# A change to a kernel

A Trainium2 kernel in Tile for eight cores. Each change is traced through the code before it is run; then its result is given, and at the end why.

## The kernel

This version passes the check below.

~~~python
from concourse import bass, mybir
from concourse.libnrt import PhysicalAddress, get_dma_mask_from_physical, logical_to_physical_core_id
BF = mybir.dt.bfloat16
F32 = mybir.dt.float32
ALU = mybir.AluOpType
ACT = mybir.ActivationFunctionType
AX = mybir.AxisListType
CORES = ("core_a", "core_b", "hbm")
def input_shard_spec():
    return {
        "x": (CORES, None, None),
        "cond_128": (CORES, None),
        "L0_ffn_base_w": (CORES, None),
        "L0_ffn_A": (CORES, None),
        "L0_ffn_router_w": (CORES, None),
        "L0_ffn_B": (CORES, None, None),
        "L1_ffn_base_W": (CORES, None),
        "L1_ffn_gate_W": (None, CORES),
        "L1_ffn_lora_A": (None, None, CORES),
        "L1_ffn_lora_B": (None, CORES, None),
    }
def kernel(tc, ins, outs):
    nc = tc.nc
    out = outs[0]
    NT = 4
    with (
        nc.allow_low_precision("bf16 activations"),
        nc.allow_non_contiguous_dma("small strided loads"),
        tc.tile_pool(name="const", bufs=1) as cp,
        tc.tile_pool(name="work", bufs=2) as wp,
        tc.tile_pool(name="dr", bufs=2, space=bass.MemoryType.DRAM) as dp,
        tc.tile_pool(name="acc", bufs=4, space=bass.MemoryType.PSUM) as accp,
        tc.tile_pool(name="tp", bufs=2, space=bass.MemoryType.PSUM) as tpp,
        tc.tile_pool(name="sm", bufs=2, space=bass.MemoryType.PSUM) as smp,
    ):
        def acc():
            return accp.tile([128, 512], F32, tag="acc", name="acc")
        def tpb():
            return tpp.tile([128, 1024], BF, tag="tp", name="tpb")
        def sm():
            return smp.tile([128, 512], F32, tag="sm", name="smp")
        def accb():
            return accp.tile([128, 1024], BF, tag="acc", name="accb")
        def ct(shape, dt, name):
            return cp.tile(shape, dt, name=name, tag=name)
        xp = [ct([128, 1032], BF, f"xp{t}") for t in range(NT)]
        cw = ct([64, 144], BF, "cw")
        cwp = ct([64, 23, 16], BF, "cwp")
        nw = cp.tile([128, 1024], BF, name="nw", tag="n2k", bufs=4)
        nar = cp.tile([10, 1024], BF, name="nar", tag="n2k", bufs=4)
        nB = cp.tile([128, 2, 512], BF, name="nB", tag="n2k", bufs=4)
        nW = cp.tile([128, 1024], BF, name="nW", tag="n2k", bufs=4)
        nla = ct([112, 2, 128], BF, "nla")
        ng_ = ct([28, 128], BF, "ng")
        nlb = ct([28, 128, 8], BF, "nlb")
        cnat = ct([8, 128], BF, "cnat")
        ccw = ct([64, 128], BF, "ccw")
        fsb = ct([128, 64], BF, "fsb")
        w0 = ct([128, 128], BF, "w0")
        w1 = ct([128, 128], BF, "w1")
        w2 = ct([128, 8], BF, "w2")
        b0 = ct([128, 1], BF, "b0")
        b1 = ct([128, 1], BF, "b1")
        b2 = ct([8, 8], BF, "b2")
        bk = ct([8, 64], BF, "bk")
        wd2 = ct([128, 4, 2, 64], BF, "wd2")
        bbb = ct([128, 1024], BF, "bbb")
        T = ct([128, 2, 8, 64], BF, "T")
        ident = ct([128, 128], BF, "ident")
        m16 = ct([128, 16], BF, "m16")
        mg8 = ct([128, 8], BF, "mg8")
        sel = ct([8, 4, 2, 64], BF, "sel")
        Sx = [ct([128, 8, 130], BF, f"Sx{t}") for t in range(NT)]
        Hs = [ct([128, 8, 32], BF, f"H{t}") for t in range(2)]
        BD = ct([128, 4, 128], BF, "BD")
        wz = ct([128, 128], BF, "wz")
        dum = ct([1, 8], BF, "dum")
        W1 = ct([128, 8, 1104], BF, "W1")
        W2 = ct([128, 8, 1024], BF, "W2")
        W3 = ct([128, 8, 1532], BF, "W3")
        S1 = ct([128, 1104], BF, "S1")
        S2 = ct([128, 1024], BF, "S2")
        S3 = ct([128, 1532], BF, "S3")
        OG = [ct([128, 7, 1024], BF, f"OG{t}") for t in range(NT)]
        xc = {t: cp.tile([128, 1032], BF, name=f"xc{t}", tag=f"ot{t - 2}") for t in (2, 3)}
        xq = {t: cp.tile([128, 8, 130], BF, name=f"xq{t}", tag=f"ot{t}") for t in (2, 3)}
        xD = {t: dp.tile([8, 128, 130], BF, name=f"xD{t}", tag="xD") for t in (2, 3)}
        st = {}
        E = mybir.EngineType
        with tc.collective(
            replica_groups=[list(range(8))],
            shared_outs=[W1[:], W2[:], W3[:], *[o[:] for o in OG]],
            sems=17,
        ) as cc, tc.manual_schedule(engines={E.PE, E.DVE, E.Activation, E.Pool, E.SP}):
            xf = ins["x"].rearrange("n c l -> (n c) l")
            la = ins["L1_ffn_lora_A"].rearrange("e r d -> (e r) d")
            def ldx(eng, t):
                eng.dma_start(out=xp[t][:, 4:1028], in_=xf[t * 128:(t + 1) * 128, :])
            nc.sync.dma_start(out=nw[:], in_=ins["L0_ffn_base_w"][:, :])
            nc.sync.dma_start(out=nar[0:8, :], in_=ins["L0_ffn_A"][:, :])
            ldx(nc.sync, 0)
            nc.sync.dma_start(out=nar[8:10, :], in_=ins["L0_ffn_router_w"][:, :])
            nc.sync.dma_start(out=cw[:], in_=ins["L0_cond_weight"].rearrange("o c k -> o (c k)"))
            ldx(nc.sync, 1)
            nc.sync.dma_start(
                out=nB[:], in_=ins["L0_ffn_B"].rearrange("e (p i) r -> p e (i r)", i=8))
            nc.sync.dma_start(out=w0[:], in_=ins["L1_cond_W0"][:, :])
            nc.sync.dma_start(out=b0[:], in_=ins["L1_cond_b0"][:].unsqueeze(1))
            nc.sync.dma_start(out=w1[:], in_=ins["L1_cond_W1"][:, :])
            nc.sync.dma_start(out=b1[:], in_=ins["L1_cond_b1"][:].unsqueeze(1))
            nc.gpsimd.memset(ident[:], 0.0)
            nc.gpsimd.affine_select(
                out=ident[:], in_=ident[:], compare_op=ALU.not_equal, fill=1.0, base=0,
                pattern=[[-1, 128]], channel_multiplier=1)
            nc.gpsimd.dma_start(out=cnat[:], in_=ins["cond_128"][:, :])
            nc.gpsimd.dma_start(out=ccw[:], in_=ins["L0_cond_c_weight"][:, :])
            nc.gpsimd.dma_start(out=fsb[:], in_=ins["fside_S_0"][:].partition_broadcast(128))
            nc.vector.memset(wz[:], 0.0)
            nc.vector.memset(dum[:], 0.0)
            nc.vector.memset(cwp[:], 0.0)
            for z in (xp[0], xp[1], xc[2], xc[3]):
                nc.vector.memset(z[:, 0:4], 0.0)
                nc.vector.memset(z[:, 1028:1032], 0.0)
            for t in (2, 3):
                nc.vector.memset(xq[t][:, :, 129:130], 0.0)
            nc.vector.memset(BD[:], 0.0)
            for h in Hs:
                nc.vector.memset(h[:, :, 28:32], 0.0)
            nc.vector.reduce_sum(out=m16[:], in_=ident[:].rearrange("p (g c) -> p c g", c=16), axis=AX.X)
            nc.vector.reduce_sum(out=mg8[:], in_=ident[:].rearrange("p (g c) -> p g c", c=16), axis=AX.X)
            nc.scalar.activation(out=dum[:], in_=dum[:], func=ACT.Gelu)
            pz = sm()
            for i in range(26):
                nc.tensor.matmul(pz[:, 0:128], lhsT=wz[:], rhs=wz[:], start=True, stop=True)
            nwv = nw[:].rearrange("o (j p) -> o p j", p=8)
            narv = nar[:].rearrange("o (j p) -> o p j", p=8)
            S1v = S1[:].rearrange("j (p f) -> j p f", p=8)
            p1 = [accb(), accb()]
            for p in range(8):
                nc.tensor.transpose(p1[p // 4][:, p % 4 * 128:(p % 4 + 1) * 128], nwv[:, 7 - p, :], ident[:])
            p1b = tpb()
            for p in range(8):
                nc.tensor.transpose(p1b[:, p * 10:(p + 1) * 10], narv[:, 7 - p, :], ident[0:10, 0:10])
            nc.scalar.copy(out=S1v[:, 0:4, 0:128], in_=p1[0][:, 0:512].rearrange("j (p f) -> j p f", p=4))
            nc.vector.tensor_copy(out=S1v[:, 4:8, 0:128], in_=p1[1][:, 0:512].rearrange("j (p f) -> j p f", p=4))
            nc.vector.tensor_copy(out=S1v[:, :, 128:138], in_=p1b[:, 0:80].rearrange("j (p f) -> j p f", p=8))
            nc.vector.tensor_copy(out=cwp[:, 7:16, :], in_=cw[:].rearrange("o (c k) -> o k c", k=9))
            for h in range(2):
                lo, hi = h * 552, (h + 1) * 552
                inc = cc.remote_dma_broadcast_einops(
                    W1[:, :, lo:hi], S1[:, lo:hi], remote_sem=cc.sems[h], repeat="R p f -> S p R f")
                cc.wait_inc(cc.sems[h], inc, acquire=[W1[:, :, lo:hi]])
            xg = ins["x"].rearrange("n (g c) l -> c (n g) l", g=4)
            nc.gpsimd.dma_start(out=xc[2][:, 4:1028], in_=xg[:, 16:24, :])
            nB2 = cp.tile([128, 8, 128], BF, name="nB2", tag="n2k", bufs=4)
            nc.gpsimd.tensor_copy(out=nB2[:].rearrange("p i (e r) -> p i e r", e=2),
                                  in_=nB[:].rearrange("p e (i r) -> p i e r", i=8))
            nc.gpsimd.dma_start(out=w2[:], in_=ins["L1_cond_W2"][:, :])
            nc.gpsimd.dma_start(out=b2[:], in_=ins["L1_cond_b2"][:].partition_broadcast(8))
            nc.gpsimd.dma_start(out=bk[:], in_=ins["L1_cond_bias_k"][:, :])
            nc.gpsimd.memset(sel[:], 1.0)
            nc.gpsimd.affine_select(
                out=sel[:], in_=sel[:], compare_op=ALU.is_equal, fill=0.0, base=0,
                pattern=[[-2, 4], [-1, 2], [0, 64]], channel_multiplier=1)
            nc.gpsimd.memset(S3[:, 1276:1532], 0.0)
            def toeplitz():
                pT = tpb()
                for u in range(16):
                    nc.tensor.transpose(
                        pT[:, u * 64:(u + 1) * 64], cwp[:, u:u + 8, :].rearrange("o u c -> o (u c)"), ident[0:64, 0:64])
                nc.scalar.copy(out=T[:].rearrange("p b u o -> p (b u o)"), in_=pT[:])
            def late_loads():
                nc.gpsimd.dma_start(out=bbb[:], in_=ins["L0_ffn_base_b"][:].partition_broadcast(128))
                nc.gpsimd.dma_start(out=xc[3][:, 4:1028], in_=xg[:, 24:32, :])
                for d in range(2):
                    nc.gpsimd.dma_start(
                        out=wd2[:, :, d, :],
                        in_=ins["L1_cond_weight"].rearrange("(h k) o i u -> (k o) h (i u)", k=2))
                nc.gpsimd.dma_start(out=nla[:], in_=la.rearrange("(q p) d -> p q d", q=2))
                nc.gpsimd.dma_start(out=ng_[:], in_=ins["L1_ffn_gate_W"][:, :])
                nc.gpsimd.dma_start(out=nlb[:], in_=ins["L1_ffn_lora_B"][:, :, :])
                regroup(2)
                nc.gpsimd.dma_start(out=nW[:], in_=ins["L1_ffn_base_W"][:, :])
                regroup(3)
                for t in (2, 3):
                    xd = xD[t][:]
                    nc.sync.dma_start(
                        out=Sx[t][:].rearrange("p e j -> p (e j)"),
                        in_=bass.AP(xd.tensor, xd.offset, [[1040, 128], [1, 1040]]))
            def regroup(t):
                nc.gpsimd.tensor_copy(
                    out=xq[t][:, :, 0:129], in_=xc[t][:].rearrange("p (j q) -> p q j", q=8))
                nc.sync.dma_start(out=xD[t][:].rearrange("q p j -> p q j"), in_=xq[t][:])
            def shard2():
                p2 = accb()
                for i in range(8):
                    nc.tensor.transpose(p2[:, i * 128:(i + 1) * 128], nB2[:, i, :], ident[:])
                S2v = S2[:].rearrange("k (o i) -> k i o", i=8)
                p2v = p2[:].rearrange("k (i o) -> k i o", i=8)
                nc.scalar.mul(out=S2v, in_=p2v, mul=0.5)
                inc = cc.remote_dma_broadcast_einops(W2[:], S2[:], remote_sem=cc.sems[2], repeat="R p f -> S p R f")
                cc.wait_inc(cc.sems[2], inc, acquire=[W2[:]])
            def send_w3(k, lo, hi):
                inc = cc.remote_dma_broadcast_einops(
                    W3[:, :, lo:hi], S3[:, lo:hi], remote_sem=cc.sems[k], repeat="R p f -> S p R f")
                cc.wait_inc(cc.sems[k], inc, acquire=[W3[:, :, lo:hi]])
            def shard3a():
                p3 = tpb()
                for c in range(8):
                    nc.tensor.transpose(p3[:, c * 128:(c + 1) * 128], nW[:, c * 128:(c + 1) * 128], ident[:])
                nc.scalar.copy(out=S3[:, 0:1024], in_=p3[:])
                send_w3(3, 0, 1024)
            def shard3b():
                for r in range(8):
                    p = r % 4 * 32
                    nc.scalar.mul(out=S3[p:p + 28, 1276 + r // 4 * 128:1404 + r // 4 * 128], in_=nlb[:, :, r], mul=2.0)
                p3b = tpb()
                for q in range(2):
                    nc.tensor.transpose(p3b[:, q * 112:(q + 1) * 112], nla[:, q, :], ident[0:112, 0:112])
                nc.tensor.transpose(p3b[:, 224:252], ng_[:], ident[0:28, 0:28])
                nc.vector.tensor_copy(out=S3[:, 1024:1276], in_=p3b[:, 0:252])
                send_w3(4, 1024, 1532)
            cT = ct([128, 72], BF, "cT")
            ctxb = ct([128, 8, 64], F32, "ctxb")
            def ctx():
                pc = smp.tile([128, 1024], BF, tag="sm", name="pc")
                nc.tensor.transpose(pc[:, 0:8], cnat[:], ident[0:8, 0:8])
                nc.tensor.transpose(pc[:, 8:72], ccw[:], ident[0:64, 0:64])
                nc.vector.tensor_copy(out=cT[:], in_=pc[:, 0:72])
            def ctx2():
                px = acc()
                for n in range(8):
                    nc.tensor.matmul(px[:, n * 64:(n + 1) * 64], lhsT=cT[:, n:n + 1].broadcast_to([128, 128]), rhs=cT[:, 8:72], start=True, stop=True)
                nc.vector.tensor_tensor(
                    out=ctxb[:], in0=px[:].rearrange("p (n o) -> p n o", n=8),
                    in1=fsb[:].unsqueeze(1).broadcast_to([128, 8, 64]), op=ALU.add)
            def mlp(i):
                w, b = ((w0, b0), (w1, b1))[i]
                h = cT[:, 0:8] if i == 0 else st["h"]
                ph = sm()
                nc.tensor.matmul(ph[:, 0:8], lhsT=w[:], rhs=h, start=True, stop=True)
                hT_ = ct([128, 8], BF, f"hmlp{i}")
                nc.scalar.activation(out=hT_[:], in_=ph[:, 0:8], func=ACT.Gelu, bias=b[:])
                st["h"] = hT_[:]
            def att_l():
                pa = sm()
                nc.tensor.matmul(pa[0:8, 0:8], lhsT=st["h"], rhs=w2[:], start=True, stop=True)
                al = ct([8, 8], F32, "al")
                nc.vector.tensor_tensor(out=al[:], in0=pa[0:8, 0:8], in1=b2[:], op=ALU.add)
                am = ct([8, 1], F32, "am")
                nc.vector.reduce_max(out=am[:], in_=al[:], axis=AX.X)
                nc.vector.tensor_scalar_mul(out=am[:], in0=am[:], scalar1=-1.0)
                ae = ct([8, 8], F32, "ae")
                asum = ct([8, 1], F32, "asum")
                nc.scalar.activation(out=ae[:], in_=al[:], func=ACT.Exp, bias=am[:], accum_out=asum[:])
                st["ae"] = ae, asum
            def att_s():
                ae, asum = st["ae"]
                nc.vector.reciprocal(out=asum[:], in_=asum[:])
                att = ct([8, 8], BF, "att")
                nc.vector.tensor_scalar_mul(out=att[:], in0=ae[:], scalar1=asum[:])
                st["att"] = att
            aggb = ct([128, 8, 64], F32, "aggb")
            attT = ct([8, 8], BF, "attT")
            M = ct([128, 4, 8, 64], BF, "M")
            wT = ct([128, 8, 64], BF, "wT")
            def att_t():
                pt = tpb()
                nc.tensor.transpose(pt[0:8, 0:8], st["att"][:], ident[0:8, 0:8])
                nc.scalar.copy(out=attT[:], in_=pt[0:8, 0:8])
            def att_b():
                ps = sm()
                for c in range(4):
                    nc.tensor.matmul(ps[:, c * 8:(c + 1) * 8], lhsT=sel[:, c, :, :].rearrange("k h o -> k (h o)"),
                                     rhs=st["att"][:], start=True, stop=True)
                pb = tpp.tile([128, 512], F32, tag="tp", name="pb")
                for n in range(8):
                    nc.tensor.matmul(pb[:, n * 64:(n + 1) * 64], lhsT=attT[:, n:n + 1].broadcast_to([8, 128]), rhs=bk[:], start=True, stop=True)
                attb = ct([128, 4, 8], BF, "attb")
                nc.scalar.copy(out=attb[:], in_=ps[:, 0:32].rearrange("p (t k) -> p t k", t=4))
                nc.scalar.copy(out=aggb[:], in_=pb[:].rearrange("p (n o) -> p n o", n=8))
                st["attb"] = attb
            def trans_w():
                pw = sm()
                for h in range(4):
                    nc.tensor.matmul(pw[:, h * 128:(h + 1) * 128],
                                     lhsT=wd2[:, h, :, :].rearrange("p d i -> p (d i)"), rhs=ident[:],
                                     start=True, stop=True)
                nc.vector.tensor_copy(out=wT[:].rearrange("p k o -> p (k o)"), in_=pw[:])
            def mul_w(t):
                nc.gpsimd.tensor_tensor(
                    out=M[:, t, :, :], in0=wT[:], in1=st["attb"][:, t, :].unsqueeze(2).broadcast_to([128, 8, 64]),
                    op=ALU.mult)
            def add_w(i):
                v = slice(2 * i, 2 * i + 2)
                a1 = cp.tile([128, 2, 4, 64], F32, name=f"a1{i}", tag=f"Sx{i}")
                nc.gpsimd.tensor_tensor(out=a1[:], in0=M[:, v, 0:4, :], in1=M[:, v, 4:8, :], op=ALU.add)
                st["a1", i] = a1
            def mix_w():
                a2 = cp.tile([128, 4, 2, 64], F32, name="a2", tag="hT0")
                for i in range(2):
                    a1 = st["a1", i]
                    nc.vector.tensor_tensor(
                        out=a2[:, 2 * i:2 * i + 2, :, :], in0=a1[:, :, 0:2, :], in1=a1[:, :, 2:4, :], op=ALU.add)
                for d in range(2):
                    q = slice(64 * d, 64 * d + 64)
                    nc.vector.tensor_tensor(out=BD[q, :, q], in0=a2[q, :, 0, :], in1=a2[q, :, 1, :], op=ALU.add)
            xb = [xp[t][:, 4:1028] for t in range(NT)]
            def bias_x(t):
                eng = nc.vector if t == 0 else nc.gpsimd
                eng.tensor_tensor(out=xb[t], in0=xb[t], in1=bbb[:], op=ALU.add)
            def copy(fast, dst, src):
                if fast:
                    nc.vector.tensor_copy(out=dst, in_=src)
                else:
                    nc.scalar.copy(out=dst, in_=src)
            hT = [ct([128, 8, 128], BF, f"hT{t}") for t in range(NT)]
            def conv_a(t):
                pq = accb()
                for q in range(8):
                    nc.tensor.transpose(pq[:, q * 128:(q + 1) * 128], xp[t][:, q:q + 1024:8], ident[:])
                xT = wp.tile([128, 8, 8, 16], BF, tag="xT", name="xT")
                pv = pq[:].rearrange("j (q n c) -> j q n c", q=8, n=8)
                xv = xT[:].rearrange("j n q c -> j q n c")
                ed = wp.tile([128, 8, 16], BF, tag="ed", name="ed")
                nc.vector.tensor_tensor(
                    out=ed[:], in0=xp[t][:, 1024:1032].unsqueeze(2).broadcast_to([128, 8, 16]),
                    in1=m16[:].unsqueeze(1).broadcast_to([128, 8, 16]), op=ALU.mult)
                copy(True, xv, pv)
                st["xT", t] = xT
                st["ed", t] = ed
            def conv_b(t):
                xT = st["xT", t]
                pq2 = tpb()
                for n in range(8):
                    nc.tensor.transpose(
                        pq2[:, n * 128:(n + 1) * 128], xT[:, n, :, :].rearrange("j q c -> j (q c)"), ident[:])
                pe = sm()
                nc.tensor.matmul(pe[:, 0:8], lhsT=st["ed", t][:].rearrange("p q c -> p (q c)"), rhs=mg8[:],
                                 start=True, stop=True)
                pv2 = pq2[:].rearrange("p (n j) -> p n j", n=8)
                copy(t == 1, Sx[t][:, :, 0:128], pv2)
                nc.vector.tensor_copy(out=Sx[t][:, :, 128:129], in_=pe[:, 0:8].unsqueeze(2))
            def conv_mm(t):
                for n in range(2):
                    po = acc()
                    for g in range(4):
                        for b in range(2):
                            nc.tensor.matmul(
                                po[:, g * 128:(g + 1) * 128].rearrange("j (p o) -> j p o", p=8),
                                lhsT=Sx[t][:, 4 * n + g, b:b + 128],
                                rhs=T[:, b, :, 16 * g:16 * g + 16], start=(b == 0), stop=(b == 1))
                    nc.vector.tensor_tensor(
                        out=hT[t][:, :, n * 64:(n + 1) * 64].rearrange("j p (g o) -> j g p o", g=4),
                        in0=po[:].rearrange("j (g p o) -> j g p o", g=4, p=8),
                        in1=ctxb[:, 2 * t + n, :].rearrange("j (g o) -> j g o", g=4).unsqueeze(2)
                        .broadcast_to([128, 4, 8, 16]),
                        op=ALU.add)
            W1v = W1[:].rearrange("j r (p f) -> j r p f", p=8)
            x1 = [cp.tile([128, 1024], BF, name=f"x1{t}", tag="n2k", bufs=4) for t in range(NT)]
            yT = [ct([128, 8, 128], BF, f"yT{t}") for t in range(3)]
            ots = [cp.tile([128, 1024], BF, name=f"ot{t}", tag=f"ot{t}") for t in range(NT)]
            def topk_gate(lg, n, eps, out):
                m8 = wp.tile([128, 8], F32, tag="m8", name="m8")
                nc.vector.max(out=m8[:], in_=lg)
                nm = wp.tile([128, 1], F32, tag="nm", name="nm")
                nc.vector.tensor_scalar_mul(out=nm[:], in0=m8[:, 0:1], scalar1=-1.0)
                E = wp.tile([128, n], F32, tag=f"E{n}", name="E")
                Z = wp.tile([128, 1], F32, tag="Z", name="Z")
                Ev = E[:].rearrange("p (a b) -> p a b", b=lg.shape[2]) if len(lg.shape) == 3 else E[:]
                nc.scalar.activation(out=Ev, in_=lg, func=ACT.Exp, bias=nm[:], accum_out=Z[:])
                s = wp.tile([128, 1], F32, tag="s", name="s")
                nc.vector.scalar_tensor_tensor(
                    out=out, in0=lg, scalar=m8[:, 1:2], in1=Ev, op0=ALU.is_ge, op1=ALU.mult, accum_out=s[:])
                if eps:
                    nc.vector.scalar_tensor_tensor(
                        out=s[:], in0=Z[:], scalar=eps, in1=s[:], op0=ALU.mult, op1=ALU.add)
                r = wp.tile([128, 1], F32, tag="r", name="r")
                nc.vector.reciprocal(out=r[:], in_=s[:])
                return r
            def logits0(t):
                ps0 = sm()
                pv = ps0[:, 0:80].rearrange("p (r f) -> p r f", r=8)
                for p in range(8):
                    nc.tensor.matmul(pv, lhsT=hT[t][:, p, :], rhs=W1v[:, :, p, 128:138],
                                     start=(p == 0), stop=(p == 7))
                hid = pv[:, :, 0:8]
                if t < 2:
                    Em = wp.tile([128, 16], F32, tag="Em16", name="Em")
                    r = topk_gate(pv[:, :, 8:10], 16, 1e-6, Em[:].rearrange("p (a b) -> p a b", b=2))
                    hs = wp.tile([128, 64], BF, tag="hs", name="hs")
                    nc.vector.tensor_scalar_mul(
                        out=hs[:].rearrange("p (a b) -> p a b", a=8), in0=hid, scalar1=r[:])
                    P = wp.tile([128, 16, 64], BF, tag="P", name="P")
                    for k in range(2):
                        e8 = slice(8 * k, 8 * k + 8)
                        nc.vector.tensor_tensor(
                            out=P[:, e8, :], in0=hs[:].unsqueeze(1).broadcast_to([128, 8, 64]),
                            in1=Em[:, e8].unsqueeze(2).broadcast_to([128, 8, 64]), op=ALU.mult)
                    st["P", t] = P
                else:
                    hE = wp.tile([128, 144], BF, tag="hE", name="hE")
                    r = topk_gate(pv[:, :, 8:10], 16, 1e-6, hE[:, 128:144].rearrange("p (b a) -> p a b", b=2))
                    for d in range(2):
                        nc.vector.tensor_scalar_mul(
                            out=hE[:, 64 * d:64 * d + 64].rearrange("p (a b) -> p a b", a=8), in0=hid, scalar1=r[:])
                    st["hE", t] = hE
            def spread_p(t):
                hE = st["hE", t]
                pp = tpb()
                nc.tensor.transpose(pp[0:16, 128:256], hE[:, 128:144], ident[:])
                nc.tensor.transpose(pp[:, 0:128], hE[:, 0:128], ident[:])
                eT = wp.tile([16, 128], BF, tag="eT", name="eT")
                nc.vector.tensor_copy(out=eT[:], in_=pp[0:16, 128:256])
                h2 = wp.tile([128, 128], BF, tag="h2", name="h2")
                nc.scalar.copy(out=h2[:], in_=pp[:, 0:128])
                eD = dp.tile([16, 128], BF, tag="eD", name="eD")
                nc.sync.dma_start(out=eD[:], in_=eT[:])
                cb = cp.tile([128, 8, 128], BF, tag="S2" if t == 2 else "S1", name="cb")
                ea = eD[:]
                src = bass.AP(ea.tensor, ea.offset, [[1024, 2], [0, 64], [1, 1024]])
                nc.sync.dma_start(out=cb[:].rearrange("p c m -> p (c m)"), in_=src)
                st["cb", t] = cb, h2
            def mul_p(t):
                cb, h2 = st["cb", t]
                PT = wp.tile([128, 8, 128], BF, tag="PT", name="PT")
                nc.vector.tensor_tensor(
                    out=PT[:], in0=cb[:], in1=h2[:].unsqueeze(1).broadcast_to([128, 8, 128]), op=ALU.mult)
                st["PT", t] = PT
            def base0(t, h, ps):
                if (t, h) not in st:
                    st[t, h] = acc()
                av = st[t, h][:].rearrange("p (r f) -> p r f", r=4)
                for p in ps:
                    nc.tensor.matmul(av, lhsT=hT[t][:, p, :], rhs=W1v[:, 4 * h:4 * h + 4, p, 0:128],
                                     start=(p == 0), stop=False)
            def tr_p(t):
                P = st["P", t]
                pp = tpb()
                for c in range(8):
                    nc.tensor.transpose(pp[:, c * 128:(c + 1) * 128],
                                        P[:, 2 * c:2 * c + 2, :].rearrange("p e r -> p (e r)"), ident[:])
                PT = wp.tile([128, 8, 128], BF, tag="PT", name="PT")
                ppv = pp[:].rearrange("p (c m) -> p c m", c=8)
                for k in range(2):
                    nc.scalar.copy(out=PT[:, 4 * k:4 * k + 4, :], in_=ppv[:, 4 * k:4 * k + 4, :])
                st["PT", t] = PT
            def delta0(t, h):
                PT, a = st["PT", t], st[t, h]
                for c in range(8):
                    nc.tensor.matmul(a[:], lhsT=PT[:, c, :], rhs=W2[:, c, h * 512:(h + 1) * 512],
                                     start=False, stop=(c == 7))
                nc.vector.tensor_tensor(out=x1[t][:, h * 512:(h + 1) * 512], in0=a[:],
                                        in1=xb[t][:, h * 512:(h + 1) * 512], op=ALU.add)
            def cond1(t):
                y = yT[t % 3]
                for h in range(2):
                    py = acc()
                    for c in range(4):
                        d = 4 * h + c
                        nc.tensor.matmul(py[:, c * 128:(c + 1) * 128], lhsT=x1[t][:, d * 128:(d + 1) * 128],
                                         rhs=BD[:, t, :], start=True, stop=True)
                    nc.vector.tensor_tensor(
                        out=y[:, 4 * h:4 * h + 4, :], in0=py[:].rearrange("p (c m) -> p c m", c=4),
                        in1=aggb[:, 2 * t:2 * t + 2, :].rearrange("p n o -> p (n o)").unsqueeze(1)
                        .broadcast_to([128, 4, 128]), op=ALU.add)
            def logits1(t):
                y = yT[t % 3]
                ps1 = sm()
                for c in range(8):
                    nc.tensor.matmul(ps1[:, 0:252], lhsT=y[:, c, :], rhs=W3[:, c, 1024:1276],
                                     start=(c == 0), stop=(c == 7))
                Em = wp.tile([128, 28], F32, tag="Em28", name="Em")
                r = topk_gate(ps1[:, 224:252], 28, 0.0, Em[:])
                H = Hs[t % 2]
                nc.vector.scalar_tensor_tensor(
                    out=H[:, :, 0:28], in0=ps1[:, 0:224].rearrange("p (e r) -> p r e", e=28), scalar=r[:],
                    in1=Em[:].unsqueeze(1).broadcast_to([128, 8, 28]), op0=ALU.mult, op1=ALU.mult)
                st["H", t] = H
            def base1(t, i, w, cs=range(8)):
                n = w // 128
                if ("o", t, i) not in st:
                    st["o", t, i] = acc()
                a = st["o", t, i]
                y = yT[t % 3]
                av = a[:, 0:w].rearrange("p (r f) -> p r f", r=n)
                for c in cs:
                    nc.tensor.matmul(av, lhsT=y[:, c, :], rhs=W3[:, n * i:n * i + n, c * 128:(c + 1) * 128],
                                     start=(c == 0), stop=False)
            def tr_h(t):
                H = st["H", t]
                pp = tpb()
                for q in range(2):
                    nc.tensor.transpose(pp[:, q * 128:(q + 1) * 128],
                                        H[:, 4 * q:4 * q + 4, :].rearrange("p r e -> p (r e)"), ident[:])
                HT = wp.tile([128, 2, 128], BF, tag="HT", name="HT")
                nc.scalar.copy(out=HT[:], in_=pp[:, 0:256].rearrange("p (q m) -> p q m", q=2))
                st["HT", t] = HT
            def lora1(t, i, w):
                n = w // 128
                a, HT = st["o", t, i], st["HT", t]
                av = a[:, 0:w].rearrange("p (r f) -> p r f", r=n)
                for q in range(2):
                    nc.tensor.matmul(
                        av, lhsT=HT[:, q, :], rhs=W3[:, n * i:n * i + n, 1276 + q * 128:1276 + (q + 1) * 128],
                        start=False, stop=(q == 1))
                nc.vector.tensor_tensor(out=ots[t][:, w * i:w * i + w], in0=a[:, 0:w],
                                        in1=x1[t][:, w * i:w * i + w], op=ALU.add)
            def out1(t, i, w):
                base1(t, i, w)
                lora1(t, i, w)
            conv_a(0)
            ctx()
            toeplitz()
            conv_a(1)
            conv_b(0)
            ctx2()
            shard2()
            conv_b(1)
            mlp(0)
            conv_mm(0)
            late_loads()
            mlp(1)
            conv_mm(1)
            base0(0, 0, range(4))
            base0(0, 1, range(4))
            base0(1, 0, range(4))
            att_l()
            base0(1, 1, range(4))
            att_s()
            logits0(0)
            base0(0, 0, range(4, 8))
            logits0(1)
            base0(0, 1, range(4, 8))
            base0(1, 0, range(4, 8))
            tr_p(0)
            att_t()
            base0(1, 1, range(4, 8))
            att_b()
            bias_x(0)
            bias_x(1)
            delta0(0, 0)
            trans_w()
            tr_p(1)
            shard3b()
            for t in range(4):
                mul_w(t)
            delta0(0, 1)
            shard3a()
            add_w(0)
            add_w(1)
            conv_mm(2)
            delta0(1, 0)
            logits0(2)
            delta0(1, 1)
            spread_p(2)
            ldx(nc.sync, 2)
            ldx(nc.sync, 3)
            bias_x(2)
            bias_x(3)
            mix_w()
            conv_mm(3)
            base0(2, 0, range(8))
            base0(2, 1, range(4))
            cond1(0)
            base0(2, 1, range(4, 8))
            cond1(1)
            mul_p(2)
            logits1(0)
            logits1(1)
            delta0(2, 0)
            logits0(3)
            delta0(2, 1)
            base1(0, 0, 512)
            tr_h(0)
            cond1(2)
            spread_p(3)
            lora1(0, 0, 512)
            out1(0, 1, 512)
            base0(3, 0, range(8))
            logits1(2)
            base0(3, 1, range(4))
            tr_h(1)
            base0(3, 1, range(4, 8))
            mul_p(3)
            out1(1, 0, 512)
            out1(1, 1, 512)
            delta0(3, 0)
            tr_h(2)
            out1(2, 0, 256)
            delta0(3, 1)
            out1(2, 1, 256)
            cond1(3)
            out1(2, 2, 256)
            logits1(3)
            out1(2, 3, 256)
            base1(3, 0, 256, range(4))
            tr_h(3)
            base1(3, 0, 256, range(4, 8))
            lora1(3, 0, 256)
            out1(3, 1, 256)
            out1(3, 2, 256)
            out1(3, 3, 256)
            pieces = [(t, 512 * h, 512) for t in range(2) for h in range(2)]
            pieces += [(t, 256 * i, 256) for t in (2, 3) for i in range(4)]
            pieces = [(t, lo, w, cc.sems[5 + k]) for k, (t, lo, w) in enumerate(pieces)]
            ov = out.rearrange("(r t n) c l -> r t (n c) l", r=8, t=NT)
            ovr = out.rearrange("(r t n) c l -> t (n c) r l", r=8, t=NT)
            def phys(arm, rank):
                return logical_to_physical_core_id(arm.logical - arm.logical % 8 + rank, arm.node_id_4)
            for arm in tc.SwitchCoreId([mybir.EngineType.Pool, mybir.EngineType.SP], n=256):
                rank = arm.logical % 8
                root = phys(arm, 0)
                if rank:
                    pa = PhysicalAddress.from_phys(root, node_id=arm.node_id_4)
                    for t, lo, w, sem in pieces:
                        cc.remote_dma(
                            OG[t][:, rank - 1, lo:lo + w], ots[t][:, lo:lo + w], remote_sem=sem,
                            pid=pa.pnc, routing_id=pa.rid,
                            dma_engine_mask=get_dma_mask_from_physical(arm.pa.phys, root))
                else:
                    inc = sum(bin(get_dma_mask_from_physical(phys(arm, r), root)).count("1") for r in range(1, 8))
                    for t, lo, w, sem in pieces:
                        nc.sync.dma_start(out=ov[0, t][:, lo:lo + w], in_=ots[t][:, lo:lo + w])
                        cc.wait_inc(sem, inc, acquire=[OG[t][:, :, lo:lo + w]])
                        nc.sync.dma_start(out=ovr[t][:, 1:8, lo:lo + w], in_=OG[t][:, :, lo:lo + w])
~~~

## The check

Each version is built for the chip and then run in the instruction-level simulator with its race detector on. The run must end, and the outputs must be finite and agree with the reference within bounds. A version can fail by a data race, a semaphore race, a deadlock, NaN or inf, wrong values, a read of memory that it has not written, or a refusal by the build. The simulator fills memory that was never written with NaN and refuses most reads of bytes that still belong to an earlier tile. Tile gives a tile its slot at its first write; tiles of one tag take their slots in the order in which the code first writes them, while other ready work may be reordered; a deadlock over slots is found when the kernel is built. The race detector takes semaphore waits and drains, with what follows from them, as order. Queue order serves between TensorE's matmuls and transposes, except in the row-tile case below; on another engine it does not order a compute instruction's write after an earlier compute instruction's read, whatever the distance. It also counts as data races, when nothing orders them, two engines on one PSUM bank and 32-partition quadrant, reads included; two matmuls from different row tiles of one tiling mode into one bank and quadrant; and two Pool instructions in which different Q7 cores both read or both write the same 16 partitions, the cores being counted from each operand's start partition. A wait on an engine's compute instruction covers its earlier compute instructions. Most reads of SBUF or PSUM bytes last written under another tensor's name are refused, padding included.

## Change 1, to the kernel above

~~~diff
--- before.py
+++ after.py
@@ -96,10 +96,11 @@
             la = ins["L1_ffn_lora_A"].rearrange("e r d -> (e r) d")
             def ldx(eng, t):
                 eng.dma_start(out=xp[t][:, 4:1028], in_=xf[t * 128:(t + 1) * 128, :])
-            nc.sync.dma_start(out=nw[:], in_=ins["L0_ffn_base_w"][:, :])
-            nc.sync.dma_start(out=nar[0:8, :], in_=ins["L0_ffn_A"][:, :])
+            for q in (slice(0, 64), slice(64, 128)):
+                nc.sync.dma_start(out=nw[q, :], in_=ins["L0_ffn_base_w"][q, :])
+            nc.scalar.dma_start(out=nar[0:8, :], in_=ins["L0_ffn_A"][:, :])
+            nc.scalar.dma_start(out=nar[8:10, :], in_=ins["L0_ffn_router_w"][:, :])
             ldx(nc.sync, 0)
-            nc.sync.dma_start(out=nar[8:10, :], in_=ins["L0_ffn_router_w"][:, :])
             nc.sync.dma_start(out=cw[:], in_=ins["L0_cond_weight"].rearrange("o c k -> o (c k)"))
             ldx(nc.sync, 1)
             nc.sync.dma_start(
@@ -136,8 +137,10 @@
             narv = nar[:].rearrange("o (j p) -> o p j", p=8)
             S1v = S1[:].rearrange("j (p f) -> j p f", p=8)
             p1 = [accb(), accb()]
-            for p in range(8):
-                nc.tensor.transpose(p1[p // 4][:, p % 4 * 128:(p % 4 + 1) * 128], nwv[:, 7 - p, :], ident[:])
+            for q in (slice(0, 64), slice(64, 128)):
+                for p in range(8):
+                    nc.tensor.transpose(
+                        p1[p // 4][:, p % 4 * 128 + q.start:p % 4 * 128 + q.stop], nwv[q, 7 - p, :], ident[q, q])
             p1b = tpb()
             for p in range(8):
                 nc.tensor.transpose(p1b[:, p * 10:(p + 1) * 10], narv[:, 7 - p, :], ident[0:10, 0:10])
@@ -510,9 +513,9 @@
                 base1(t, i, w)
                 lora1(t, i, w)
             conv_a(0)
-            ctx()
             toeplitz()
             conv_a(1)
+            ctx()
             conv_b(0)
             ctx2()
             shard2()
~~~

### Trace

1. The hunks in order.
   - Loads: `nw` is filled by two SP DMAs of 64 partitions each. The two `nar` loads (partitions 0:8 and 8:10) move from the SP queue to the Activation queue. Tag `n2k` (4 slots) is touched.
   - Transposes: the eight `nw` transposes with K=128 become sixteen with K=64, over partitions 0:64 and then 64:128. They write the two PSUM tiles of `p1` (tag `acc`, one 2 KiB bank each) and use `ident[q, q]`.
   - Call order: `ctx()` moves from before `toeplitz()` to after `conv_a(1)`. It touches tag `sm`, `cT`, `cnat` and `ccw`.

2. Loads of `nw`. `nw` is [128, 1024] BF and the source is indexed with the same `q`, so each DMA moves [64, 1024]. Trips: q=0:64 fills partitions 0..63, and q=64:128 fills 64..127. Together they cover all 128. Are any bytes left unwritten before the transposes read them? `nwv[q, 7 - p, :]` reads partitions of the same `q`, at columns 8j + 7 - p for j in 0..127, all inside 0..1023. Each read has one DMA as its writer, and Tile derives the wait from the access history.

3. Loads of `nar`. Activation can issue a plain DMA and is listed in `manual_schedule`. Both loads keep the bf16 dtype. The two DMAs write partitions 0:8 and 8:10, which are disjoint, so their completion order does not matter. The reader `narv[:, 7 - p, :]` spans 10 partitions and depends on both. Does the `n2k` slot order change? First writes were nw, nar, nB, and they still stand in that order in the code; `nB2`, `nW` and the `x1` tiles follow as before. The order of claims is unchanged.

4. Operands of the new transposes. `nwv[q, 7 - p, :]` is [64 partitions, 128] with a step of 8 elements, and it acts as the stationary operand. `ident[q, q]` is [64, 64]; for q=64:128 it takes rows and columns 64..127, where the diagonal is 1. It starts at partition 64, as does the data, so the quadrants agree and 64 is a legal row-tile start. The output is [128, 64] BF.

5. Output columns, by trips.
   - q=0:64, p=0: `p1[0]` columns 0:64. p=3: `p1[0]` 384:448. p=4: `p1[1]` 0:64. p=7: `p1[1]` 384:448.
   - q=64:128, p=0: `p1[0]` 64:128. p=3: `p1[0]` 448:512. p=7: `p1[1]` 448:512.

   Every run is 64 elements long, starts on a 4-byte boundary and has unit step, so each pair fills one aligned word. Columns 0:512 of each tile are fully covered, and in `p1[p // 4]` partition j, column p % 4 * 128 + o receives nw[o, 8j+7-p], as the unsplit form gave. A later bf16 transpose clears the bank's bits but not its data, and nothing accumulates here. The values are right if the writes are ordered.

6. Are the writes ordered? The first eight transposes contract over partitions 0..63 and occupy the row tile at row 0, 64 rows high. The second eight contract over partitions 64..127 and occupy the row tile at row 64. Both groups have 128 output partitions, so the tiling mode is the same (64 rows by 128 columns). The output partitions are 0..127 in both groups, hence all four quadrants. The bank is also shared: q=0:64, p=3 writes `p1[0]` bytes 768:896, and q=64:128, p=0 writes `p1[0]` bytes 128:256 of the same 2 KiB bank. The columns are disjoint, but the Trainium skill's PSUM page says that different row tiles may not access one PSUM bank at the same time and that software must synchronise them, with PSUM_COLLISION as the result otherwise.

7. Could queue order close this? Between TensorE's matmuls and transposes it serves, except across row tiles of one tiling mode in one bank and quadrant, and this is that case. Four transposes (q=0:64, p=4..7) stand between the last row-0 write of `p1[0]` and the first row-64 write. They are on the same engine with no wait on TensorE itself, so they add no order.

8. Could the DMA wait close it? The q=64:128 transposes wait for the second `nw` DMA. That DMA depends on no TensorE instruction: it is issued from SP right after the first half, so its completion says nothing about the q=0:64 transposes.

9. Could a dependency tracked by Tile close it? The readers of `p1` are the `nc.scalar.copy` of `p1[0]` and the `nc.vector.tensor_copy` of `p1[1]`, and both come after all sixteen transposes. No other engine touches `p1` between the two groups. Two TensorE writes into one tile get queue order only. Both groups write the same tile object, so no slot release stands between them either. The suspicion holds for `p1[0]` and equally for `p1[1]` (q=0:64 p=7 against q=64:128 p=4).

10. Is there a K=64 neighbour in the passing code that would show this pattern accepted? `toeplitz()` uses `ident[0:64, 0:64]` and `cwp` at partitions 0..63, always the row tile at 0. `tr_p`, `conv_b` and `delta0` use all 128 rows. `shard3b` has K=112 and K=28, both starting at partition 0. No printed matmul outside the changed loop starts its operands at partition 64, so the changed loop is the first to place two row tiles of one mode in a bank.

11. The move of `ctx()`. The `sm` claims were pz, pc, then pe in `conv_b(0)`; `conv_a` and `toeplitz` claim no `sm` tile, so the sequence is still pz, pc, pe. `tp` claims are p1b, pT, pq2, unchanged. `acc` claims are p1 twice, then pq of `conv_a(0)` and `conv_a(1)`, then px of `ctx2`. `cT` is written in `ctx()` and first read in `ctx2()`, still later. `cnat` and `ccw` are loaded on the Pool queue well before. Nothing breaks here.

12. Weighing. The loads, slot order, values and moved call all hold. The one fault is the pair of row tiles (rows 0..63 and rows 64..127) writing one bank and the same quadrants with nothing but TensorE queue order between them. It occurs near the kernel's start, on every core, and does not depend on the schedule, since no wait on TensorE can stand between the groups. The build has no printed reason to refuse the operands. The forecast is that the race detector will report a data race on the PSUM bank of `p1[0]`.

Verdict before the run: it fails with a data race (chance of passing: 6 in 100).

### Result

The version failed with a data race.

~~~text
concourse.bass_interp.WorkerRaceCondition: Worker process crashed during simulation: 2 (exit code 1), 3 (exit code 1), 4 (exit code 1), 6 (exit code 1), 7 (exit code 1), 8 (exit code 1)
Worker 2 raised bass_rust.PsumBankConflict: PSUM bank conflict (core 1): PE WRITE(accb_236) and the earlier PE WRITE(accb_236) both use PSUM bank 0, partitions 0-31, and nothing orders them: the earlier instruction is PE instruction #60 and engine PE is only synchronized with PE instructions through #0. PSUM collision: two Tensor Engine matmuls from different row tiles (stationary operands at SBUF partitions 0 and 64, tiling mode 64x128) write the same PSUM bank quadrant (partitions 0-127 and 0-127) without ordering. The PE array runs different row tiles of one tiling mode concurrently; on trn [cut]
Prior Instruction I-241 :  PE Matmult out=[dt.bfloat16@accb_236_set+384:[[1024, 128], [1, 64]]] in=[dt.bfloat16@ident_137_set:[[128, 64], [1, 64]], dt.bfloat16@nw_117_set+4:[[1024, 64], [8, 128]]] start_tensor_calc=True stop_tensor_calc=True is_transpose=True tile_size=(64, 128) tile_position=(0, 0) ldweights=False  layer=timed_kernel
Current Instruction I-246 :  PE Matmult out=[dt.bfloat16@accb_236_set+64:[[1024, 128], [1, 64]]] in=[dt.bfloat16@ident_137_set+8256:[[128, 64], [1, 64]], dt.bfloat16@nw_117_set+65543:[[1024, 64], [8, 128]]] start_tensor_calc=True stop_tensor_calc=True is_transpose=True tile_size=(64, 128) tile_position=(64, 0) ldweights=False  layer=timed_kernel
Prior Instruction Traceback:
File "kernel.py", line 142, in kernel
nc.tensor.transpose(
Current Instruction Traceback:
File "kernel.py", line 142, in kernel
~~~

## Trying a fix

Step 6 found this fault. The message's prior instruction, I-241 at element 384, is its q=0:64, p=3 transpose; I-246 at element 64 is q=64:128, p=0. Both write `accb_236`, which is `p1[0]`, at tile_position (0, 0) and (64, 0). The message is cut after "on trn".

~~~diff
--- before.py
+++ after.py
@@ -141,10 +141,10 @@
                 for p in range(8):
                     nc.tensor.transpose(
-                        p1[p // 4][:, p % 4 * 128 + q.start:p % 4 * 128 + q.stop], nwv[q, 7 - p, :], ident[q, q])
+                        p1[q.start // 64][:, p * 64:(p + 1) * 64], nwv[q, 7 - p, :], ident[q, q])
             p1b = tpb()
             for p in range(8):
                 nc.tensor.transpose(p1b[:, p * 10:(p + 1) * 10], narv[:, 7 - p, :], ident[0:10, 0:10])
-            nc.scalar.copy(out=S1v[:, 0:4, 0:128], in_=p1[0][:, 0:512].rearrange("j (p f) -> j p f", p=4))
-            nc.vector.tensor_copy(out=S1v[:, 4:8, 0:128], in_=p1[1][:, 0:512].rearrange("j (p f) -> j p f", p=4))
+            nc.scalar.copy(out=S1v[:, :, 0:64], in_=p1[0][:, 0:512].rearrange("j (p f) -> j p f", p=8))
+            nc.vector.tensor_copy(out=S1v[:, :, 64:128], in_=p1[1][:, 0:512].rearrange("j (p f) -> j p f", p=8))
             nc.vector.tensor_copy(out=S1v[:, :, 128:138], in_=p1b[:, 0:80].rearrange("j (p f) -> j p f", p=8))
             nc.vector.tensor_copy(out=cwp[:, 7:16, :], in_=cw[:].rearrange("o (c k) -> o k c", k=9))
~~~

Each row tile now writes only its own bank: `p1[0]` for rows 0..63, `p1[1]` for rows 64..127. Eight runs of 64 fill columns 0:512 of each, and the two copies place them at 0:64 and 64:128 of every `S1v` group. The `acc` claims stay two, and later users of both slots wait for the copies. What remains is a hidden fault elsewhere in the change, such as the `nar` loads on Activation, which the run had not judged. Chance of passing: 90 in 100.

The patched version passed the check.

The run confirms that one bank per row tile satisfies the check and that the rearranged copies still fill `S1` rightly; the patched version was not run on a chip. The patch cures the fault, adds no wait, and gives up no part of the change. The two queue moves, of the `nar` loads and of `ctx()`, passed together with the rest, so no run tested either alone. The code shows no other place to mend.

## Why change 1 failed

The deciding rule is in the message and in the Trainium skill's PSUM page: different row tiles of one tiling mode may not write one bank and quadrant unordered, and disjoint columns do not help. Before the change each `nw` transpose took all 128 rows, a single row tile, so TensorE queue order was enough.

By that page, a real overlap on a chip raises a collision (error 1004) or silently gives wrong sums. Whether these transposes, with four between, would overlap there is not run.

The trace in hindsight. The forecast was right, and steps 6 and 7 decided it: the first found the shared bank, the second closed the queue-order escape with the very pair that the run then reported.

Step 3's "Both loads keep the bf16 dtype" rests on input dtypes that are not printed. The build did produce a program, which settles the doubt about operand refusal in step 12. The claim in step 9 that `p1[1]` is equally affected fits the code, but the printed message names one tile. The patched version separates the row tiles in both banks, so its pass does not test that claim alone. The trace named no second fault, and the patched version met none.

To carry over. When transposes or matmuls start their operands at different partitions, as after a split over the contraction partitions, check whether they are different row tiles of one tiling mode. If they are, they must not write the same PSUM bank and 32-partition quadrant unless a wait or an explicit drain separates them; disjoint columns and TensorE queue order do not suffice. One bank per row tile, as in the patch, is the simple way to meet this.
